# A change to a kernel

A Trainium2 kernel in raw Bass. Each change is traced through the code before it is run; then its result is given, and at the end why.

## The inputs

The reference program's inputs, by name, type and shape:

~~~text
x: float32 [4, 256, 256]
ctx_2048: float32 [4, 256, 256]
mask_BxS2_bk0: bool [4, 256]
L0_attn_Wq: float32 [256, 2048]
L0_attn_bq: float32 [2048]
L0_attn_Wk: float32 [256, 512]
L0_attn_bk: float32 [512]
L0_attn_Wv: float32 [256, 512]
L0_attn_bv: float32 [512]
L0_attn_Wo: float32 [2048, 256]
L0_attn_bo: float32 [256]
L0_ffn_c_fc: float32 [256, 1024]
L0_ffn_c_proj: float32 [256, 1024]
L1_attn_w_q: float32 [256, 256]
L1_attn_w_k: float32 [256, 256]
L1_attn_w_v: float32 [256, 256]
L1_attn_w_o: float32 [256, 256]
L1_xattn_wq: float32 [256, 256]
L1_xattn_bq: float32 [256]
L1_xattn_wkv: float32 [512, 256]
L1_xattn_bkv: float32 [512]
L1_xattn_wp: float32 [256, 256]
L1_xattn_bp: float32 [256]
L1_ffn_w1: float32 [1024, 256]
L1_ffn_b1: float32 [1024]
L1_ffn_w2: float32 [256, 1024]
L1_ffn_b2: float32 [256]
L2_attn_Wq: float32 [256, 256]
L2_attn_Wk: float32 [64, 256]
L2_attn_Wv: float32 [64, 256]
L2_attn_Wo: float32 [256, 256]
L2_ffn_router_w: float32 [8, 256]
L2_ffn_w1: float32 [8, 256, 64]
L2_ffn_w2: float32 [8, 64, 256]
L2_ffn_w3: float32 [8, 256, 64]
L3_attn_W_in: float32 [256, 1024]
L3_attn_conv_w: float32 [512, 1, 3]
L3_attn_conv_b: float32 [512]
L3_attn_W_x: float32 [512, 160]
L3_attn_W_dt: float32 [128, 512]
L3_attn_b_dt: float32 [512]
L3_attn_A_log: float32 [512, 16]
L3_attn_D: float32 [512]
L3_attn_W_out: float32 [512, 256]
L3_xattn_ln_w: float32 [256]
L3_xattn_ln_b: float32 [256]
L3_xattn_wq: float32 [2048, 256]
L3_xattn_wq_scale: float32 []
L3_xattn_q_in_scale: float32 [256]
L3_xattn_wqx: float32 [2048, 256]
L3_xattn_wqx_scale: float32 []
L3_xattn_qx_in_scale: float32 [256]
L3_xattn_wk: float32 [1024, 256]
L3_xattn_wk_scale: float32 []
L3_xattn_k_in_scale: float32 [256]
L3_xattn_wv: float32 [1024, 256]
L3_xattn_wv_scale: float32 []
L3_xattn_v_in_scale: float32 [256]
L3_xattn_w_kv_x: float32 [2048, 256]
L3_xattn_qln_w: float32 [128]
L3_xattn_qln_b: float32 [128]
L3_xattn_kln_w: float32 [128]
L3_xattn_kln_b: float32 [128]
L3_xattn_qxln_w: float32 [128]
L3_xattn_qxln_b: float32 [128]
L3_xattn_kxln_w: float32 [128]
L3_xattn_kxln_b: float32 [128]
L3_xattn_wproj: float32 [256, 4096]
L3_xattn_proj_w_scale: float32 []
L3_xattn_proj_in_scale: float32 []
L3_xattn_proj_smooth: float32 [4096]
L3_ffn_norm_w: float32 [256]
L3_ffn_router_w: float32 [32, 256]
L3_ffn_w1: float32 [32, 256, 256]
L3_ffn_w2: float32 [32, 128, 256]
L3_ffn_sg: float32 [256, 256]
L3_ffn_su: float32 [256, 256]
L3_ffn_sd: float32 [256, 256]
~~~

## The kernel

This version passes the check below. Parts that the changes do not touch are left out, as marked.

~~~python
from contextlib import ExitStack
import numpy as np
import concourse.bass as bass
from concourse import mybir
F32 = mybir.dt.float32
BF16 = mybir.dt.bfloat16
F16 = mybir.dt.float16
I32 = mybir.dt.int32
I16 = mybir.dt.int16
U8 = mybir.dt.uint8
ALU = mybir.AluOpType
ACT = mybir.ActivationFunctionType
AX = mybir.AxisListType
B, S, D, NT = 4, 256, 256, 8
# ... lines 15 to 18 left out
WKCOLS = 22580
# ... lines 20 to 49 left out
    def __init__(self, sem, base):
        self.sem, self.base, self.count = sem, base, 0
class Signals:
    LASTING = ("w ", "even norm", "odd norm", "stage done", "params", "more params", "constants", "steps", "out")
    def __init__(self, nc, ctx):
        self.nc, self.ctx, self.made, self.idle = nc, ctx, {}, []
# ... lines 56 to 61 left out
    def up(self, name, n=1):
        self[name].count += n
        return self[name].sem, n
# ... lines 65 to 69 left out
    def __init__(self, e, own):
        self.e, self.own, self.n, self.passed = e, own.sem, 0, {}
    def wait_ge(self, signal, value):
        sem, base = (self.own, 0) if signal is self.own else (signal.sem, signal.base)
        if value > 0 and base + value > self.passed.get(sem.name, 0):
            self.passed[sem.name] = base + value
            self.e.wait_ge(sem, base + value)
# ... lines 77 to 80 left out
    def __init__(self, mem, at, end):
        self.mem, self.at, self.end = mem, at, end
# ... lines 83 to 95 left out
    def ring(self, n, *shape, dt=F32):
        return [self.new(*shape, dt=dt) for _ in range(n)]
class Base:
    def __init__(self, mem, dram, out, sig):
        self.X, self.C, self.Cb, self.Z, self.W, self.K = mem[0:6]
        self.PS, self.dram, self.out, self.sig = mem[6], dram, out, sig
        self.ps = [self.PS[:, 512 * i:512 * i + 512] for i in range(8)]
# ... lines 103 to 124 left out
    def x(self, t):
        return self.X[:, t * 256:(t + 1) * 256]
    def p(self, name):
        at, n = PL[name]
        return self.C[:, at:at + n]
# ... lines 130 to 152 left out
        self.g, self.sig = g, g.sig
# ... lines 154 to 156 left out
        self.base = 8 * sum(1 for m in NORMS if m < n and m % 2 == n % 2)
        self.tbase = 8 * sum(1 for m in NORMS if m < n and m % 2 == n % 2 and NORMS[m][2])
        self.xn = mem[:, at:at + (512 if self.turned else 2048)].rearrange("p (t d) -> p t d", d=256)
        self.xnT = mem[:, at + 512:at + 2560].rearrange("p (k n) -> p k n", k=2) if self.turned else None
        self.st, self.mv, self.rs = (g.Z[:, zat + a:zat + a + m].rearrange("p (t c) -> p t c", t=8)
                                     for a, m in ((0, 48), (48, 16), (64, 8)))
    def stats(self, v, t):
        v.wait_ge(v.own, v.n)
        v.step(v.e.bn_stats(self.st[:, t, :], self.g.x(t)).then_inc(v.own, 1))
        v.wait_ge(v.own, v.n)
        v.e.bn_aggr(self.mv[:, t, :], self.st[:, t, :]).then_inc(*self.sig.up(self.name + " moments"))
    def rstd(self, p, t):
        p.wait_ge(self.sig[self.name + " moments"], self.base + t + 1)
        r = self.rs[:, t, :]
        p.step(p.e.tensor_scalar(r, self.mv[:, t, 1:2], 1e-5, None, ALU.add).then_inc(p.own, 1))
        p.wait_ge(p.own, p.n)
        p.e.tensor_tensor(r, r, self.g.mhalf, ALU.pow).then_inc(*self.sig.up(self.name + " rstd"))
# ... lines 174 to 178 left out
        to = self.xn[:, t % 2 if self.turned else t, :]
        v.e.tensor_scalar(to, self.g.x(t), self.mv[:, t, 0:1], self.rs[:, t, :], ALU.subtract,
                          ALU.mult).then_inc(*self.sig.up(self.name + " xn"))
    def turn(self, t, i, bank):
        t.wait_ge(self.sig[self.name + " xn"], self.base + i + 1)
        t.wait_ge(self.sig[self.name + " xnT"], self.tbase + i)
        t.e.transpose(bank[:, 0:128], self.xn[:, i % 2, 0:128], self.g.ident)
        t.e.transpose(bank[:, 128:256], self.xn[:, i % 2, 128:256], self.g.ident).then_inc(*self.sig.up(self.name + " turned"))
    def keep(self, a, i, bank):
        a.wait_ge(self.sig[self.name + " turned"], self.tbase + i + 1)
        a.e.activation(self.xnT[:, :, i * 128:(i + 1) * 128], bank[:, 0:256].rearrange("p (k n) -> p k n", k=2),
                       ACT.Copy).then_inc(*self.sig.up(self.name + " xnT"))
# ... lines 191 to 206 left out
    v.step(e.tensor_reduce(am, src, AX.X, ALU.max, apply_absolute_value=True).then_inc(v.own, 1))
# ... lines 208 to 218 left out
        self.g, self.sig = g, g.sig
# ... lines 220 to 229 left out
        L, sig = self.lanes, self.sig
# ... lines 231 to 239 left out
        L, sig, C = self.lanes, self.sig, self.g.C
# ... lines 241 to 279 left out
        sig = self.sig
# ... lines 281 to 293 left out
        g, sig, L, e = self.g, self.sig, self.lanes, v.e
# ... lines 295 to 341 left out
            e.scalar_tensor_tensor(self.dst, w, half, self.tmp, ALU.is_gt, ALU.subtract).then_inc(*sig.up("ternary"))
# ... lines 343 to 379 left out
    def pool(self, p):
        sig, L, e = self.sig, self.lanes, p.e
        for _ in range(36):
            yield
        cv, sv = (L[:, c:c + 2048].rearrange("p (g n) -> p g n", n=128) for c in (2048, 0))
        p.wait_ge(sig["ctx scale"], 1)
        p.wait_ge(sig["int8 turned"], 4)
        e.tensor_tensor(sv, cv, self.f_rc.unsqueeze(2).to_broadcast([128, 16, 128]), ALU.mult).then_inc(*sig.up("ctx scaled"))
class SplitWeights:
    FIRST, N = 26, 40
    def __init__(self, g):
        self.g, self.sig = g, g.sig
# ... lines 392 to 398 left out
    def part(self, n, i):
        return self.out[n % 3].bitcast(BF16)[:, i * 512:(i + 1) * 512]
# ... lines 401 to 404 left out
        g, sig = self.g, self.sig
# ... lines 406 to 414 left out
        g, sig, e = self.g, self.sig, a.e
# ... lines 416 to 430 left out
    def pool(self, p, s):
        sig, e = self.sig, p.e
        for n in self.at(s - 1):
            p.wait_ge(sig["split second"], n + 1)
            e.tensor_tensor(self.part(n, 2), self.w[n % 3], self.part(n, 1), ALU.subtract).then_inc(*sig.up("split third"))
        for n in self.at(s):
            p.wait_ge(sig["split first"], n + 1)
            e.tensor_tensor(self.w[n % 3], self.w[n % 3], self.part(n, 0), ALU.subtract).then_inc(*sig.up("split rest"))
class L0Attn:
    LEAD, N = 5, 64
    def __init__(self, g):
        self.g, self.sig, self.ps = g, g.sig, g.ps
        keep = Area(g.K, 21500, WKCOLS)
# ... lines 444 to 448 left out
        self.P, self.T, self.st = a.ring(4, 512), a.ring(3, 512), a.ring(5, 8)
        self.Q, self.Kt, self.V, self.O = a.ring(3, 4, 256), a.ring(3, 256), a.ring(4, 256), a.ring(4, 256)
    def sp(self, d):
        self.work.sp(d)
        for s in range(-self.LEAD, self.N + 30):
            self.split.sp(d, s)
    def pe(self, t):
        g, sig, ps, e = self.g, self.sig, self.ps, t.e
        Wq, Wk, Wv, Wo = g.wk("Wq0", 2), g.wk("Wk0", 2), g.wk("Wv0", 2), g.wk("Wo0", 16)
        xnT, base = g.norms[0].xnT, g.norms[0].tbase
# ... lines 459 to 526 left out
        g, sig, ps, e = self.g, self.sig, self.ps, v.e
        bq, bk, bv = g.p("bq0"), g.p("bk0"), g.p("bv0")
        sc = float(1.0 / np.sqrt(np.float32(128.0)))
        nx, work = g.norms[1], self.work.dve(v)
# ... lines 531 to 582 left out
        g, sig, ps, e = self.g, self.sig, self.ps, a.e
# ... lines 584 to 601 left out
        g, sig, e = self.g, self.sig, p.e
        nx, work = g.norms[1], self.work.pool(p)
# ... lines 604 to 620 left out
class L0Cross:
    PHASES = 18
    PE = (17, 13, 12, 8, 6, 2, 1)
# ... lines 624 to 627 left out
        self.g, self.sig, self.ps = g, g.sig, g.ps
# ... lines 629 to 633 left out
        self.rr, self.rq, self.rqT = a.ring(4, 1024), a.ring(3, 1024, dt=BF16), a.ring(3, 8, 128, dt=BF16)
# ... lines 635 to 638 left out
    def steps(self, order):
        for step in range(NT + self.PHASES - 1):
            for ph in order:
                if 0 <= step - ph < NT:
                    yield step - ph, ph
    def sp(self, d):
        self.g.load(d, "ctxT")
    def pe(self, t):
        g, sig, ps, e = self.g, self.sig, self.ps, t.e
        for i, ph in self.steps(self.PE):
# ... lines 649 to 693 left out
        g, sig, ps, e = self.g, self.sig, self.ps, v.e
        xn = g.norms[1].xn
# ... lines 696 to 706 left out
        for i, ph in self.steps(self.DVE):
# ... lines 708 to 764 left out
    def act(self, a):
        g, sig, ps, e = self.g, self.sig, self.ps, a.e
        for i, ph in self.steps(self.ACT):
# ... lines 768 to 777 left out
            elif ph == 8:
                for c in range(2):
                    a.wait_ge(sig["l0f hidden"], 2 * i + c + 1)
                    a.wait_ge(sig["l0f rows"], i - 3)
                    e.activation(self.rr[i % 4][:, c * 512:(c + 1) * 512], ps[3 + c][:, :], ACT.Relu,
                                 scale=self.s1).then_inc(*sig.up("relu"))
# ... lines 784 to 801 left out
    def pool(self, p):
        g, sig, e = self.g, self.sig, p.e
# ... lines 804 to 811 left out
        for i, ph in self.steps(self.POOL):
            if ph == 4:
                g.norms[2].rstd(p, i)
# ... lines 815 to 821 stand in the diff
        return self.nx, tile
    def __init__(self, g, a, spare):
        self.g, self.sig, self.ps = g, g.sig, g.ps
        self.per = self.PER // 4
        self.N = self.NB * self.per
        self.T = a.ring(2, 3, 512) if self.CAUSAL else a.ring(2, 4, 512)
        self.hi = a.ring(4, 512, dt=BF16)
        self.minus = {name: a.new(128, dt=BF16) for name in self.MINUS}
        self.V = [spare.new(2, self.VHEADS, 32) for _ in range(2)]
        self.quads, self.rows, self.rowsT, self.inv = a.ring(6, 256), a.ring(3, 256), a.ring(2, 2, 128), a.ring(2, 16)
        self.M, self.rest = a.ring(2, 2, 4, 2), a.ring(2, 16)
        self.Mq = a.ring(2, self.MROWS, 256, dt=BF16)
        self.ones, self.one = a.new(4, dt=BF16), a.new(1)
        self.nx = g.norms[self.NEXT]
        self.schedule()
    def schedule(self):
# ... lines 838 to 847 left out
        self.plan, self.number, self.made_rest, rest = {}, {}, {}, 0
        for u, (q, kind, n, c) in enumerate(sorted(at, key=lambda x: x[0])):
# ... lines 850 to 853 left out
        units = sorted((4 * self.per * b + q, kind, b, c) for b in range(self.NB) for kind, c, q in self.UNITS)
        self.units, self.index = {}, {}
        for u, (q, kind, b, c) in enumerate(units):
# ... lines 857 to 859 left out
        self.made, self.kept, count = {}, {}, {"act": 0, "dve": 0}
        for q in sorted(self.units):
            for u, kind, b, c, n in self.units[q]:
                who = self.levels(kind, b)[n][1]
                count[who] += 1
                self.made[u, n], self.kept[u, n] = len(self.made) + 1, (who, count[who])
        self.last = {self.index[kind, b, c]: len(self.levels(kind, b)) - 1 for q, kind, b, c in units}
        self.quarters = range(min(self.units), max(self.plan) + 6)
# ... lines 868 to 876 stand in the diff
        return self.g.p("rowm")[:, n:n + 1]
    def wait_part(self, eng, u, n):
        who, count = self.kept[u, n]
        eng.wait_ge(self.s("parts of " + who), count)
# ... lines 881 to 911 stand in the diff
                m = t.e.matmul(bank[:, i * 256:(i + 1) * 256], W[:, k, (c + i) * 128:(c + i + 1) * 128], x[:, k, b * 256:(b + 1) * 256],
                               start=i == 0 and k == 0, stop=k == 1, skip_group_check=True)
        return m
    def pe_scores(self, t, s, p):
# ... lines 916 to 920 left out
        if self.causal(b):
            for j in range(2):
                t.e.matmul(self.ps[j][:, :].rearrange("p (i n) -> p i n", n=256)[:, :, 0:128], self.g.identb,
                           self.g.maskb.rearrange("p (i n) -> p i n", i=1).to_broadcast([128, 2, 128]), start=True, stop=False,
                           skip_group_check=True)
        for q0, to, n in ((0, 0, 128), (128, 128, 256)) if self.causal(b) else ((0, 0, 256), (128, 256, 256)):
# ... lines 927 to 932 left out
    def pe_probabilities(self, t, s, p):
# ... lines 934 to 937 left out
        if self.causal(b):
            for j in range(2):
                t.e.matmul(self.ps[2 + j][:, 0:256].rearrange("p (i n) -> p i n", n=128), self.g.maskb,
                           self.g.identb.rearrange("p (i n) -> p i n", i=1).to_broadcast([128, 2, 128]), start=True, stop=False,
                           skip_group_check=True)
# ... lines 943 to 955 left out
    def probabilities(self, s, k, r):
        T = self.T[s % 2]
# ... lines 958 to 960 left out
    def pe_values(self, t, s):
# ... lines 962 to 967 left out
        for k in range(2):
            lo = 128 * k if self.causal(b) else 0
            for r in range(4):
                m = t.e.matmul(self.ps[4][32 * r:32 * r + 32, lo:256], self.V[b % 2][:, k, self.value_head(c, r), :],
                               self.probabilities(s, k, r), start=k == 0, stop=k == 1,
                               skip_group_check=True)
        m.then_inc(*self.up("quads"))
    def pe_rest(self, t, kind, n, c):
# ... lines 976 to 990 left out
        elif kind == "project":
            Wo = self.out_weights(t, n)
            t.wait_ge(self.s("kept"), self.number["flip", n, 0] + 1)
            for k in range(2):
                m = e.matmul(bank[:, 0:256], self.rowsT[n % 2][:, k, :], Wo[:, k, :], start=k == 0, stop=k == 1)
        else:
            nx, i = self.after(n)
# ... lines 998 to 1004 stand in the diff
            m = e.tensor_scalar(to, g.identb, self.MINUS[name] if name == "all" else self.mask(self.MINUS[name]), None, ALU.mult)
        m.then_inc(*self.up("minus"))
        e.tensor_reduce(self.one, g.p("sel")[:, 16:19], AX.X, ALU.max).then_inc(*self.up("constants"))
# ... lines 1008 to 1040 stand in the diff
    def part(self, u, kind, b, c, n):
        to = self.levels(kind, b)[n][0]
        if to == "hi":
            return self.hi[u % 3]
        if to == "mid":
            return self.hi[3]
        return (self.Q if kind == "q" else self.K)[b % self.SETS][to][:, c:c + 2, :].rearrange("p a n -> p (a n)")
    def copy_parts(self, eng, q, who):
        for u, kind, b, c, n in self.units.get(q, ()):
# ... lines 1050 to 1065 left out
    def maximum(self, v, s, p):
        e, to = v.e, self.M[s // 2 % 2][:, s % 2, 2 * p:2 * p + 2, :]
# ... lines 1068 to 1076 left out
    def keep_maximum(self, v, n):
        v.wait_ge(self.s("logits"), 4 * (n - 2) + 4)
        v.e.tensor_copy(self.R[n % 2], self.ps[7].bitcast(BF16)[:, 0:256]).then_inc(*self.up("kept"))
    def make_rows(self, v, tile, c):
# ... lines 1081 to 1085 left out
        v.wait_ge(self.s("rest"), self.made_rest.get(("flip", tile - 3, 0), 0))
# ... lines 1087 to 1089 left out
        v.wait_ge(self.s("kept"), self.number["turn", tile, c] + 1)
        self.after_rows(v, tile)
    def head_order(self, tile, c):
        return self.rows[tile % 3].rearrange("p (c g d) -> p c g d", c=4, g=4)
    def after_rows(self, v, tile):
# ... lines 1095 to 1144 stand in the diff
        p.wait_ge(self.s("rest"), self.made_rest.get(("max", n - 2, 0), 0))
        p.wait_ge(p.own, p.n)
# ... lines 1147 to 1161 left out
                    e.tensor_copy(to, left).then_inc(*self.up("parts"))
            p.wait_ge(p.own, p.n)
    def pool_after(self, p, tile):
        pass
    def wait_x(self, v, tile):
        pass
# ... lines 1168 to 1176 left out
    def parts(self, b, c, r, probabilities):
        Q, K = self.Q[b % self.SETS], self.K[b % self.SETS]
# ... lines 1179 to 1183 left out
class L1Heads(SmallHeads):
    PER, VHEADS, DV, PREPARED, SETS, MROWS, NB, CAUSAL = 16, 16, 16, 0, 3, 1, 2 * B, False
    UNITS = [("q", 0, -20), ("k", 0, -18), ("q", 2, -16), ("k", 2, -14), ("v", 0, -11), ("v", 1, -9)]
    MINUS = {"low": 0, "high": 1, "all": -1.0}
    LEVELS = {"q": [("hi", "act", "low"), (0, "dve", "low"), (1, "act", None)],
# ... lines 1189 to 1195 stand in the diff
        self.am, self.ax = a.new(NT, 3), a.new(NT, 3)
        self.Q = [[a.new(4, 256, dt=BF16) for _ in range(2)] for _ in range(self.SETS)]
        self.K = [[a.new(4, 256, dt=BF16) for _ in range(3)] for _ in range(self.SETS)]
        self.R = a.ring(2, 256, dt=BF16)
    def causal(self, b):
        return b < B
    def levels(self, kind, b):
        if kind == "v":
            return [("v", "act" if b < B else "dve", None)]
        return self.LEVELS[kind]
    def after(self, tile):
# ... lines 1207 to 1219 stand in the diff
            return nx.apply(v, i)
        v.wait_ge(self.sig[nx.name + " turned"], nx.tbase + i - 1)
        v.wait_ge(self.sig[nx.name + " rstd"], nx.base + i + 1)
        v.wait_ge(self.sig[nx.name + " moments"], nx.base + i + 1)
        to = nx.xn[:, i % 2, :]
# ... lines 1225 to 1227 left out
    def pool_after(self, p, tile):
        nx, i = self.after(tile)
        if tile >= NT:
            return
        p.wait_ge(self.sig[nx.name + " xn"], nx.base + i + 1)
        p.e.tensor_tensor(self.g.x(i), self.g.x(i), self.g.p("bp1"), ALU.add).then_inc(*self.up("biased"))
    def wait_x(self, v, tile):
        if tile >= NT:
            v.wait_ge(self.s("biased"), tile - NT + 1)
    def wait_rows(self, t, tile):
        t.wait_ge(self.s("quantised"), tile - NT + 1)
# ... lines 1239 to 1246 left out
            v.wait_ge(self.s("rest"), self.made_rest["flip", tile - 2, 0])
            chain_int8_rows(v, self.quantised[tile % 2], self.rows[tile % 3], *(self.am[:, tile - NT, c:c + 1] for c in range(3)),
                            self.up("quantised"))
    def unit(self, t, kind, b, c, bank):
# ... lines 1251 to 1256 left out
        if kind == "q" and over:
            nx = g.norms[4]
# ... lines 1259 to 1267 left out
    def copy_part(self, eng, u, kind, b, c, n, bank):
# ... lines 1269 to 1274 left out
        to, bias = self.part(u, kind, b, c, n), g.p("bq1" if kind == "q" else "bk1")
        for i in range(2):
            cs, bc = slice(i * 256, (i + 1) * 256), bias[:, c + i:c + i + 1]
            if self.levels(kind, b)[n][1] == "act":
                m = e.activation(to[:, cs], bank[:, cs], ACT.Identity, bias=bc)
            else:
                m = e.tensor_scalar(to[:, cs], bank[:, cs], bc, None, ALU.add)
# ... lines 1282 to 1321 stand in the diff
                t.wait_ge(sig["l1f hidden rows"], i + 1)
                t.wait_ge(sig["l1f hidden kept"], i)
                pb = ps[3].bitcast(BF16)
                for k in range(8):
                    m = e.transpose(pb[:, k * 128:(k + 1) * 128], self.rg[i % 3][:, k * 128:(k + 1) * 128], g.identb)
                m.then_inc(*sig.up("l1f hidden turned"))
# ... lines 1328 to 1342 stand in the diff
                v.wait_ge(sig["odd norm xn"], g.norms[5].base + i + 1)
                v.step(e.bn_stats(s0[:, 0:6], xn[:, i, :]).then_inc(v.own, 1))
                v.wait_ge(v.own, v.n)
                e.bn_aggr(s0[:, 12:14], s0[:, 0:6]).then_inc(*sig.up("l1f moments"))
            elif ph == 1:
# ... lines 1348 to 1350 left out
                e.tensor_scalar(c0[:, 2:3], c0[:, 0:1], 1.0 / 127.0, self.s1, ALU.mult, ALU.mult).then_inc(*sig.up("l1f factor"))
            elif ph == 3:
                v.wait_ge(sig["l1f factor"], i + 1)
# ... lines 1354 to 1360 stand in the diff
                v.wait_ge(sig["l1f hidden rows"], i - 2)
                self.rows(v, H, s1, c1, T, ALU.add)
# ... lines 1363 to 1374 left out
    def rows(self, v, src, st, sc, tmp, shift=ALU.subtract):
# ... lines 1376 to 1380 left out
        v.step(e.tensor_scalar(sc[:, 0:1], sc[:, 0:1], 1e-5, None, ALU.max).then_inc(v.own, 1))
        v.wait_ge(v.own, v.n)
        v.step(e.reciprocal(sc[:, 1:2], sc[:, 0:1]).then_inc(v.own, 1))
# ... lines 1384 to 1392 stand in the diff
                                    scale=self.sc[:, i, 0, 1:2]).then_inc(a.own, 1))
                a.wait_ge(a.own, a.n)
                a.wait_ge(sig["l1f turned"], i - 2)
                e.activation(self.rq[i % 3], self.r1[i % 2], ACT.Identity, bias=g.back_rnd).then_inc(*sig.up("l1f rows"))
# ... lines 1397 to 1403 stand in the diff
                a.step(e.activation(self.rh[i % 4], self.rh[i % 4], ACT.Gelu, accum_out=self.st[:, i, 1, 0:1]).then_inc(a.own, 1))
                a.wait_ge(a.own, a.n)
                a.step(e.activation(self.st[:, i, 1, 12:13], self.st[:, i, 1, 0:1], ACT.Copy, scale=-1.0 / 1024.0).then_inc(a.own, 1))
# ... lines 1407 to 1409 left out
            elif ph == 5:
                a.wait_ge(sig["l1f scaled"], i + 1)
                a.wait_ge(sig["l1f hidden turned"], i - 2)
                T = self.rt[i % 3]
                a.step(e.activation(T, T, ACT.Identity, bias=g.rnd, scale=self.sc[:, i, 1, 1:2]).then_inc(a.own, 1))
                a.wait_ge(a.own, a.n)
                e.activation(self.rg[i % 3], self.rt[i % 3], ACT.Identity, bias=g.back_rnd).then_inc(*sig.up("l1f hidden rows"))
            elif ph == 6:
                a.wait_ge(sig["l1f hidden turned"], i + 1)
                a.wait_ge(sig["l1f out"], i - 2)
# ... lines 1420 to 1429 stand in the diff
                p.step(e.tensor_scalar(s0[:, 14:15], s0[:, 13:14], 1e-5, None, ALU.add).then_inc(p.own, 1))
                p.wait_ge(p.own, p.n)
                e.tensor_tensor(s0[:, 14:15], s0[:, 14:15], g.mhalf, ALU.pow).then_inc(*sig.up("l1f rstd"))
                p.wait_ge(sig["odd norm xn"], g.norms[5].base + i + 1)
# ... lines 1434 to 1441 left out
class L2Attn(SmallHeads):
    PER, VHEADS, DV, CAUSAL, QUANT, NEXT, WO, PREPARED, SETS, MROWS = 32, 8, 8, True, False, 7, "wo2", 0, 2, 2
    UNITS = [("k", 0, -24), ("q", 0, -22), ("q", 2, -18), ("q", 4, -16), ("q", 6, -14), ("v", 0, -11), ("v", 1, -9)]
# ... lines 1445 to 1448 left out
    SCALE = float(1.0 / np.sqrt(np.float32(8.0)))
    def __init__(self, g):
        a = Area(g.K, 0, 17460)
# ... lines 1452 to 1458 stand in the diff
        d.e.dma_start(self.g.kv_parts, self.g.parts[16:24].rearrange("b p n -> p b n")).then_inc(*self.sig.up("w kv parts", 16))
    def unit(self, t, kind, b, c, bank):
        g, e = self.g, t.e
        xnT = g.norms[6].xnT
        g.loaded(t, "wq2")
        if kind != "v":
            return self.project(t, g.wk("wq2" if kind == "q" else "wk2", 2), xnT, c, b, bank)
        for k in range(2):
            m = e.matmul(bank[:, 0:64], xnT[:, k, (2 * b + c) * 128:(2 * b + c + 1) * 128], g.wk("wv2", 2)[:, k, :],
# ... lines 1468 to 1480 left out
    def parts(self, b, c, r, probabilities):
        Q, K = self.Q[b % 2], self.K[b % 2]
        second = K[2] if probabilities else K[1]
# ... lines 1484 to 1489 left out
    def keep_maximum(self, v, n):
        b, c = divmod(2 * n, self.per)
        Q2 = self.Q[b % 2][1][:, c:c + 2, :].rearrange("p c n -> p (c n)")
        v.e.scalar_tensor_tensor(Q2, Q2, self.mask(4), self.ps[7].bitcast(BF16)[:, 0:512], ALU.mult,
# ... lines 1494 to 1499 stand in the diff
        self.g, self.sig, self.ps = g, g.sig, g.ps
        a = Area(g.K, 0, 17460)
        self.ctx, self.cT = a.new(8, 256), a.new(2, 1024)
        self.bytes = a.new(256).bitcast(U8)
        self.m, self.mm, self.va = a.new(4, 256), a.new(4, 256), a.new(4)
        self.S, self.P, self.T, self.st = a.ring(3, 256), a.ring(3, 256), a.ring(3, 2, 128), a.new(NT, 4)
    def steps(self):
        for step in range(NT + self.PHASES - 1):
            for t in range(max(0, step - self.PHASES + 1), min(NT, step + 1)):
                yield t, step - t
    def sp(self, d):
        g, sig = self.g, self.sig
        d.e.dma_start(self.ctx.rearrange("p a b -> p (a b)"), g.dram["ctx"]).then_inc(*sig.up("l2c ctx", 16))
        d.e.dma_start(self.cT.rearrange("p a b -> p (a b)"), g.dram["ctxT"]).then_inc(*sig.up("l2c ctxT", 16))
        d.e.dma_start(self.bytes, g.dram["mask"].partition_broadcast(128)).then_inc(*sig.up("l2c mask", 16))
    def pe(self, t):
        g, sig, ps, e = self.g, self.sig, self.ps, t.e
        xnT = g.norms[7].xnT
        for i, ph in self.steps():
# ... lines 1519 to 1542 left out
        g, sig, ps, e = self.g, self.sig, self.ps, v.e
# ... lines 1544 to 1548 left out
        for i, ph in self.steps():
# ... lines 1550 to 1576 left out
        g, sig, ps, e = self.g, self.sig, self.ps, a.e
        for i, ph in self.steps():
# ... lines 1579 to 1591 left out
    def pool(self, p):
        for i, ph in self.steps():
            if ph == 6:
                self.g.norms[8].rstd(p, i)
# ... lines 1596 to 1598 left out
        self.g, self.sig, self.ps = g, g.sig, g.ps
# ... lines 1600 to 1605 left out
        self.r1, self.re, self.r3 = (a.ring(8, 512, dt=BF16) for _ in range(3))
# ... lines 1607 to 1615 left out
    def sp(self, d):
        pass
# ... lines 1618 to 1759 left out
    def pool(self, p):
        p.e.memset(self.ext[:, :, 8:14], PAD).then_inc(*self.sig.up("l2m padded"))
        p.e.memset(self.sel[:, :, 2:8], PAD).then_inc(*self.sig.up("l2m padded"))
        for i, tile, pair in (z for n in range(28) for z in self.routed(n - 2)):
            if pair == 3:
                self.g.norms[9].rstd(p, tile)
# ... lines 1766 to 1799 left out
    def sp(self, d):
        pass
# ... lines 1802 to 2075 left out
    def pool(self, p):
        sig, e = self.sig, p.e
        for xp in self.xp:
            for c in (0, 257):
                e.memset(xp[:, :, c:c + 1], 0.0).then_inc(*sig.up("m edges"))
        for a in self.a:
            for c in (0, 256):
                e.memset(a[:, c:c + 1], 0.0).then_inc(*sig.up("m edges"))
# ... lines 2084 to 2115 left out
    def unit(self, s):
        if 0 <= s < self.N:
            yield (s, *divmod(s, 4))
# ... lines 2119 to 2901 left out
def layout(i):
# ... lines 2903 to 2955 left out
    for n, c in WEIGHTS:
# ... lines 2957 to 2963 stand in the diff
             "w11", "w21")
    def __init__(self, g):
        self.g, self.sig = g, g.sig
    def sp(self, d):
# ... lines 2968 to 2991 left out
    def pool(self, p):
        p.wait_ge(self.sig["constants"], 5)
        for t in range(NT):
            self.g.norms[0].rstd(p, t)
    def pe(self, t):
        t.wait_ge(self.sig["constants"], 5)
        t.wait_ge(self.sig["params"], 16)
        for i in range(NT):
            self.g.norms[0].turn(t, i, self.g.ps[7])
    def act(self, a):
        a.wait_ge(self.sig["constants"], 5)
        a.wait_ge(self.sig["params"], 16)
        for i in range(NT):
            self.g.norms[0].keep(a, i, self.g.ps[7])
def program(nc, dram, out, first=0, last=12):
    with ExitStack() as ctx:
        mem = [ctx.enter_context(nc.sbuf_tensor(n, [128, c], dt)) for n, c, dt in
               (("X", 2048, F32), ("C", PCOLS, F32), ("Cb", 256, BF16), ("Z", 200, F32), ("W", WCOLS, F32), ("K", WKCOLS, F32))]
        mem.append(ctx.enter_context(nc.psum_tensor("ps", [128, 4096], F32)))
# ... lines 3011 to 3069 left out
~~~

## The check

Each version is built for the chip and then run in the instruction-level simulator with its race detector on. The run must end, and the outputs must be finite and agree with the reference within bounds. A version can fail by a data race, a semaphore race, a deadlock, NaN or inf, wrong values, a read of memory that it has not written, or a refusal by the build. The simulator fills memory that was never written with NaN and refuses most reads of bytes that still belong to an earlier tile.

## Change 1, to the kernel above

~~~diff
--- before.py
+++ after.py
@@ -815,7 +815,7 @@
             elif ph == 15:
                 g.norms[3].rstd(p, i)
 class SmallHeads:
-    LEAD, NB = 3, B
+    LEAD, NB, NAME = 3, B, "heads "
     def causal(self, b):
         return self.CAUSAL
     def after(self, tile):
@@ -868,9 +868,9 @@
     def levels(self, kind, b):
         return self.LEVELS[kind]
     def s(self, name):
-        return self.sig["heads " + name]
+        return self.sig[self.NAME + name]
     def up(self, name):
-        return self.sig.up("heads " + name)
+        return self.sig.up(self.NAME + name)
     def row(self, r):
         return slice(32 * r, 32 * r + 32)
     def mask(self, n):
@@ -881,31 +881,30 @@
     def wait_unit(self, eng, kind, b, c):
         u = self.index[kind, b, c]
         self.wait_part(eng, u, self.last[u])
-    def pe(self, t):
-        for q in self.quarters:
-            s, p, second = q // 4, q % 4 // 2, q % 2
-            if not second and 0 <= s + self.LEAD < self.N:
-                self.pe_scores(t, s + self.LEAD, p)
-            if second and 0 <= s < self.N:
-                self.pe_probabilities(t, s, p)
-            for u, kind, b, c, n in self.units.get(q, ()):
-                if n == 0:
-                    if u >= 2:
-                        self.wait_part(t, u - 2, self.last[u - 2])
-                    m = self.unit(t, kind, b, c, self.ps[5 + u % 2])
-                else:
-                    self.wait_part(t, u, n - 1)
-                    t.wait_ge(self.s("minus"), 1)
-                    m = t.e.matmul(self.ps[5 + u % 2][:, :], self.minus[self.levels(kind, b)[n - 1][2]], self.part(u, kind, b, c, n - 1),
-                                   start=False, stop=True, skip_group_check=True)
-                m.then_inc(*self.up("unit"))
-            if q % 4 == 1 and 0 <= s - 1 < self.N:
-                self.pe_values(t, s - 1)
-            for kind, b, c, u in self.plan.get(q, ()):
-                t.wait_ge(self.s("kept"), u)
-                m = self.pe_rest(t, kind, b, c)
-                if kind != "norm":
-                    m.then_inc(*self.up("rest"))
+    def pe_at(self, t, q):
+        s, p, second = q // 4, q % 4 // 2, q % 2
+        if not second and 0 <= s + self.LEAD < self.N:
+            self.pe_scores(t, s + self.LEAD, p)
+        if second and 0 <= s < self.N:
+            self.pe_probabilities(t, s, p)
+        for u, kind, b, c, n in self.units.get(q, ()):
+            if n == 0:
+                if u >= 2:
+                    self.wait_part(t, u - 2, self.last[u - 2])
+                m = self.unit(t, kind, b, c, self.ps[5 + u % 2])
+            else:
+                self.wait_part(t, u, n - 1)
+                t.wait_ge(self.s("minus"), 1)
+                m = t.e.matmul(self.ps[5 + u % 2][:, :], self.minus[self.levels(kind, b)[n - 1][2]], self.part(u, kind, b, c, n - 1),
+                               start=False, stop=True, skip_group_check=True)
+            m.then_inc(*self.up("unit"))
+        if q % 4 == 1 and 0 <= s - 1 < self.N:
+            self.pe_values(t, s - 1)
+        for kind, b, c, u in self.plan.get(q, ()):
+            t.wait_ge(self.s("kept"), u)
+            m = self.pe_rest(t, kind, b, c)
+            if kind != "norm":
+                m.then_inc(*self.up("rest"))
     def project(self, t, W, x, c, b, bank):
         for i in range(2):
             for k in range(2):
@@ -998,7 +997,7 @@
             nx.turn(t, i, bank)
             return None
         return m
-    def dve(self, v):
+    def dve_begin(self, v):
         g, e = self.g, v.e
         v.wait_ge(self.s("prepared"), self.PREPARED)
         for name, to in self.minus.items():
@@ -1008,33 +1007,34 @@
         for i in range(2):
             m = e.tensor_reduce(self.ones[:, i:i + 1], g.p("sel")[:, 3 * i:3 * i + 3], AX.X, ALU.max)
         m.then_inc(*self.up("constants"))
-        for q in self.quarters:
-            s, p, second = q // 4, q % 4 // 2, q % 2
-            if not second and 0 <= s + self.LEAD < self.N:
-                self.maximum(v, s + self.LEAD, p)
-            self.copy_parts(v, q, "dve")
-            if q % 4 == 1 and 0 <= s - 1 < self.N:
-                v.wait_ge(self.s("quads"), s)
-                if s - 1 >= 6:
-                    v.wait_ge(self.s("rest"), self.made_rest["turn", (s - 7) // self.per * 2 + 1, (s - 7) % self.per // 4])
-                e.tensor_copy(self.quads[(s - 1) % 6], self.ps[4][:, 0:256]).then_inc(*self.up("quad kept"))
-            for kind, n, c, u in self.plan.get(q, ()):
-                v.wait_ge(self.s("rest"), self.made_rest[kind, n, c] if kind != "norm" else 0)
-                if kind == "max":
-                    self.keep_maximum(v, n)
-                elif kind == "turn":
-                    self.make_rows(v, n, c)
-                elif kind == "flip" and n % 2:
-                    e.tensor_copy(self.rowsT[1], self.ps[7][:, 0:256].rearrange("p (k n) -> p k n", k=2)).then_inc(*self.up("kept"))
-                elif kind == "project":
-                    nx, i = self.after(n)
-                    self.wait_x(v, n)
-                    e.tensor_tensor(g.x(i), self.ps[7][:, 0:256], g.x(i), ALU.add).then_inc(*self.up("kept"))
-                    v.wait_ge(self.s("kept"), u + 1)
-                    nx.stats(v, i)
-            for kind, n, c, u in self.plan.get(q - 4, ()):
-                if kind == "project":
-                    self.apply_next(v, n)
+    def dve_at(self, v, q):
+        g, e = self.g, v.e
+        s, p, second = q // 4, q % 4 // 2, q % 2
+        if not second and 0 <= s + self.LEAD < self.N:
+            self.maximum(v, s + self.LEAD, p)
+        self.copy_parts(v, q, "dve")
+        if q % 4 == 1 and 0 <= s - 1 < self.N:
+            v.wait_ge(self.s("quads"), s)
+            if s - 1 >= 6:
+                v.wait_ge(self.s("rest"), self.made_rest["turn", (s - 7) // self.per * 2 + 1, (s - 7) % self.per // 4])
+            e.tensor_copy(self.quads[(s - 1) % 6], self.ps[4][:, 0:256]).then_inc(*self.up("quad kept"))
+        for kind, n, c, u in self.plan.get(q, ()):
+            v.wait_ge(self.s("rest"), self.made_rest[kind, n, c] if kind != "norm" else 0)
+            if kind == "max":
+                self.keep_maximum(v, n)
+            elif kind == "turn":
+                self.make_rows(v, n, c)
+            elif kind == "flip" and n % 2:
+                e.tensor_copy(self.rowsT[1], self.ps[7][:, 0:256].rearrange("p (k n) -> p k n", k=2)).then_inc(*self.up("kept"))
+            elif kind == "project":
+                nx, i = self.after(n)
+                self.wait_x(v, n)
+                e.tensor_tensor(g.x(i), self.ps[7][:, 0:256], g.x(i), ALU.add).then_inc(*self.up("kept"))
+                v.wait_ge(self.s("kept"), u + 1)
+                nx.stats(v, i)
+        for kind, n, c, u in self.plan.get(q - 4, ()):
+            if kind == "project":
+                self.apply_next(v, n)
     def apply_next(self, v, n):
         nx, i = self.after(n)
         nx.apply(v, i)
@@ -1095,50 +1095,52 @@
         pass
     def turned_rows(self, tile):
         return self.rows[tile % 3]
-    def act(self, a):
+    def act_begin(self, a):
         e = a.e
         a.wait_ge(self.s("prepared"), self.PREPARED)
-        for q in self.quarters:
-            s, p, second = q // 4, q % 4 // 2, q % 2
-            if second and 0 <= s < self.N:
-                a.wait_ge(self.s("logits"), 2 * s + p + 1)
-                a.wait_ge(self.s("quads"), s - 1)
-                made = self.g.PS[:, 1024:2048].rearrange("p (j n) -> p j n", j=2)
-                if not self.causal(s // self.per):
-                    to = self.T[s % 2][:, 2 * p:2 * p + 2, :]
-                else:
-                    made = made[:, :, 0:384].rearrange("p j (k n) -> p j k n", k=3)
-                    to = self.T[s % 2][:, 0:3, 256 * p:256 * p + 256].rearrange("p k (j n) -> p j k n", j=2)
-                e.activation(to, made, ACT.Exp, scale=self.SCALE).then_inc(*self.up("exp"))
-            self.copy_parts(a, q, "act")
-            for kind, n, c, u in self.plan.get(q, ()):
-                if kind == "flip" and n % 2 == 0:
-                    a.wait_ge(self.s("rest"), self.made_rest[kind, n, c])
-                    e.activation(self.rowsT[0], self.ps[7][:, 0:256].rearrange("p (k n) -> p k n", k=2),
-                                 ACT.Copy).then_inc(*self.up("kept"))
-                elif kind == "norm":
-                    nx, i = self.after(n)
-                    nx.keep(a, i, self.ps[7])
-                    a.wait_ge(self.sig[nx.name + " xnT"], nx.tbase + i + 1)
-                    e.nop().then_inc(*self.up("kept"))
-    def pool(self, p):
+    def act_at(self, a, q):
+        e = a.e
+        s, p, second = q // 4, q % 4 // 2, q % 2
+        if second and 0 <= s < self.N:
+            a.wait_ge(self.s("logits"), 2 * s + p + 1)
+            a.wait_ge(self.s("quads"), s - 1)
+            made = self.g.PS[:, 1024:2048].rearrange("p (j n) -> p j n", j=2)
+            if not self.causal(s // self.per):
+                to = self.T[s % 2][:, 2 * p:2 * p + 2, :]
+            else:
+                made = made[:, :, 0:384].rearrange("p j (k n) -> p j k n", k=3)
+                to = self.T[s % 2][:, 0:3, 256 * p:256 * p + 256].rearrange("p k (j n) -> p j k n", j=2)
+            e.activation(to, made, ACT.Exp, scale=self.SCALE).then_inc(*self.up("exp"))
+        self.copy_parts(a, q, "act")
+        for kind, n, c, u in self.plan.get(q, ()):
+            if kind == "flip" and n % 2 == 0:
+                a.wait_ge(self.s("rest"), self.made_rest[kind, n, c])
+                e.activation(self.rowsT[0], self.ps[7][:, 0:256].rearrange("p (k n) -> p k n", k=2),
+                             ACT.Copy).then_inc(*self.up("kept"))
+            elif kind == "norm":
+                nx, i = self.after(n)
+                nx.keep(a, i, self.ps[7])
+                a.wait_ge(self.sig[nx.name + " xnT"], nx.tbase + i + 1)
+                e.nop().then_inc(*self.up("kept"))
+    def pool_begin(self, p):
         e = p.e
         for V in self.V:
             e.memset(V[:, :, :, self.DV:self.DV + 1], 1.0).then_inc(*self.up("constants"))
             e.memset(V[:, :, :, self.DV + 1:32], 0.0).then_inc(*self.up("constants"))
         for Mq in self.Mq:
             p.step(e.memset(Mq, 0.0).then_inc(p.own, 1))
-        for q in self.quarters:
-            s = q // 4
-            if q % 4 == 0 and 0 <= s + self.LEAD < self.N and (s + self.LEAD) % 2:
-                self.maximum_parts(p, (s + self.LEAD) // 2)
-            for kind, n, c, u in self.plan.get(q, ()):
-                if kind == "project":
-                    nx, i = self.after(n)
-                    nx.rstd(p, i)
-            for kind, n, c, u in self.plan.get(q - 4, ()):
-                if kind == "project":
-                    self.pool_after(p, n)
+    def pool_at(self, p, q):
+        e = p.e
+        s = q // 4
+        if q % 4 == 0 and 0 <= s + self.LEAD < self.N and (s + self.LEAD) % 2:
+            self.maximum_parts(p, (s + self.LEAD) // 2)
+        for kind, n, c, u in self.plan.get(q, ()):
+            if kind == "project":
+                nx, i = self.after(n)
+                nx.rstd(p, i)
+        for kind, n, c, u in self.plan.get(q - 4, ()):
+            if kind == "project":
+                self.pool_after(p, n)
     def maximum_parts(self, p, n):
         e, M, rest, Mq = p.e, self.M[n % 2], self.rest[n % 2], self.Mq[n % 2]
         p.wait_ge(self.s("maximum"), 4 * n + 4)
@@ -1189,7 +1191,7 @@
               "k": [(0, "act", "high"), (1, "dve", "all"), (2, "act", None)]}
     SCALE, NEXT = 0.25, 5
     def __init__(self, g):
-        a, spare, more = Area(g.K, 0, WKCOLS), Area(g.W, 11264, 14336), Area(g.W, 2048, 4096)
+        a, spare, more = Area(g.K, 0, 17460), Area(g.W, 11264, 14336), Area(g.W, 2048, 4096)
         super().__init__(g, a, spare)
         self.wqv = more.new(2, 512)
         self.quantised = spare.ring(2, 256)
@@ -1207,13 +1209,12 @@
         return (self.g.norms[4], tile) if tile < NT else (self.g.norms[5], tile - NT)
     def sp(self, d):
         pass
-    def act(self, a):
-        m = None
+    def act_begin(self, a):
         for r in range(2):
             m = a.e.activation(self.wqv.rearrange("p k (h r d) -> p (k h) r d", r=2, d=16)[:, :, r, :],
                                self.g.w("wq1x").rearrange("p (k h d) -> p (k h) d", k=2, d=16), ACT.Copy)
         m.then_inc(*self.up("prepared"))
-        super().act(a)
+        super().act_begin(a)
     def apply_next(self, v, tile):
         nx, i = self.after(tile)
         if tile >= NT:
@@ -1282,40 +1283,41 @@
         return m
 class L1Ffn:
     PHASES = 14
-    def __init__(self, g):
-        self.g, self.sig, self.ps = g, g.sig, g.ps
-        a = Area(g.K, 0, 20020)
-        self.st, self.sc = a.new(NT, 2, 16), a.new(NT, 2, 4)
-        self.r1, self.rq, self.rqT = a.ring(2, 256), a.ring(3, 256, dt=BF16), a.ring(3, 2, 128, dt=BF16)
-        self.rh, self.rt = a.ring(4, 1024), a.ring(3, 1024)
-        self.squares = a.new(1024, dt=BF16)
-        self.rg, self.rgT = a.ring(3, 1024, dt=BF16), a.ring(3, 8, 128, dt=BF16)
+    def __init__(self, g, heads):
+        self.g, self.sig, self.ps, self.heads = g, g.sig, g.ps, heads
+        a, b, c = Area(g.W, 4096, 9216), Area(g.W, 14336, 19456), Area(g.K, 17460, 20020)
+        self.rh = a.ring(4, 1024)
+        self.st, self.sc, self.r1 = a.new(NT, 2, 16), a.new(NT, 2, 4), a.ring(2, 256)
+        self.rt, self.squares, self.rg = b.ring(3, 1024), b.new(1024, dt=BF16), b.ring(3, 1024, dt=BF16)
+        self.rq, self.rqT, self.rgT = c.ring(3, 256, dt=BF16), c.ring(3, 2, 128, dt=BF16), c.ring(3, 8, 128, dt=BF16)
         (w1, self.s1), (w2, self.s2) = g.tern["w11"], g.tern["w21"]
         self.w1, self.w2 = w1.rearrange("p (k n) -> p k n", k=2), w2.rearrange("p (k n) -> p k n", k=8)
-    def steps(self):
-        for step in range(NT + self.PHASES - 1):
-            for t in range(max(0, step - self.PHASES + 1), min(NT, step + 1)):
-                yield t, step - t
-    def sp(self, d):
+    STEPS = NT + PHASES - 1
+    def tiles(self, step):
+        return [(t, step - t) for t in range(max(0, step - self.PHASES + 1), min(NT, step + 1))]
+    def sp(self, d, heads):
+        d.wait_ge(heads.s("unit"), len(heads.made))
         for name in ("wq2", "wk2", "wv2", "wo2"):
             self.g.load(d, name)
-    def pe(self, t):
+    def pe_at(self, t, step):
         g, sig, ps, e = self.g, self.sig, self.ps, t.e
-        t.wait_ge(sig["w ternary"], 64)
-        for i, ph in self.steps():
+        for i, ph in self.tiles(step):
             if ph == 2:
                 t.wait_ge(sig["l1f rows"], i + 1)
                 t.wait_ge(sig["l1f kept"], i)
-                pb = ps[0].bitcast(BF16)
+                t.wait_ge(self.heads.s("exp"), 2 * self.heads.N)
+                pb = ps[2].bitcast(BF16)
                 for k in range(2):
                     m = e.transpose(pb[:, k * 128:(k + 1) * 128], self.rq[i % 3][:, k * 128:(k + 1) * 128], g.identb)
                 m.then_inc(*sig.up("l1f turned"))
             elif ph == 3:
+                t.wait_ge(sig["w ternary"], 64)
                 t.wait_ge(sig["l1f kept"], i + 1)
                 t.wait_ge(sig["l1f biased"], 2 * i)
+                t.wait_ge(self.heads.s("maximum"), 2 * self.heads.N)
                 for c in range(2):
                     for k in range(2):
-                        m = e.matmul(ps[1 + c][:, :], self.rqT[i % 3][:, k, :], self.w1[:, k, c * 512:(c + 1) * 512],
+                        m = e.matmul(ps[c][:, :], self.rqT[i % 3][:, k, :], self.w1[:, k, c * 512:(c + 1) * 512],
                                      start=k == 0, stop=k == 1)
                     m.then_inc(*sig.up("l1f hidden"))
             elif ph == 6:
@@ -1328,15 +1330,17 @@
             elif ph == 7:
                 t.wait_ge(sig["l1f hidden kept"], i + 1)
                 t.wait_ge(sig["l1f x"], i)
+                t.wait_ge(self.heads.s("quad kept"), self.heads.N)
                 for j in range(8):
                     m = e.matmul(ps[4][:, 0:256], self.rgT[i % 3][:, j, :], self.w2[:, j, :], start=j == 0, stop=j == 7)
                 m.then_inc(*sig.up("l1f out"))
             elif ph == 11:
-                g.norms[6].turn(t, i, ps[5])
-    def dve(self, v):
+                t.wait_ge(self.heads.s("kept"), len(self.heads.number))
+                g.norms[6].turn(t, i, ps[7])
+    def dve_at(self, v, step):
         g, sig, ps, e = self.g, self.sig, self.ps, v.e
         xn = g.norms[5].xn
-        for i, ph in self.steps():
+        for i, ph in self.tiles(step):
             s0, s1, c0, c1 = self.st[:, i, 0, :], self.st[:, i, 1, :], self.sc[:, i, 0, :], self.sc[:, i, 1, :]
             H, T = self.rh[i % 4], self.rt[i % 3]
             if ph == 0:
@@ -1354,7 +1358,7 @@
                 for c in range(2):
                     v.wait_ge(sig["l1f hidden"], 2 * i + c + 1)
                     cs = slice(c * 512, (c + 1) * 512)
-                    e.scalar_tensor_tensor(H[:, cs], ps[1 + c][:, :], c0[:, 2:3], g.p("b1f")[:, cs], ALU.mult,
+                    e.scalar_tensor_tensor(H[:, cs], ps[c][:, :], c0[:, 2:3], g.p("b1f")[:, cs], ALU.mult,
                                            ALU.add).then_inc(*sig.up("l1f biased"))
             elif ph == 5:
                 v.wait_ge(sig["l1f hidden rstd"], i + 1)
@@ -1384,9 +1388,9 @@
         v.wait_ge(v.own, v.n)
         v.step(e.tensor_scalar(sc[:, 1:2], sc[:, 1:2], 127.0, None, ALU.mult).then_inc(v.own, 1))
         v.wait_ge(v.own, v.n)
-    def act(self, a):
+    def act_at(self, a, step):
         g, sig, ps, e = self.g, self.sig, self.ps, a.e
-        for i, ph in self.steps():
+        for i, ph in self.tiles(step):
             if ph == 1:
                 a.wait_ge(sig["l1f factor"], i + 1)
                 a.step(e.activation(self.r1[i % 2], self.r1[i % 2], ACT.Identity, bias=g.rnd,
@@ -1397,7 +1401,7 @@
             elif ph == 2:
                 a.wait_ge(sig["l1f turned"], i + 1)
                 a.wait_ge(sig["l1f hidden"], 2 * i - 4)
-                e.activation(self.rqT[i % 3], ps[0].bitcast(BF16)[:, 0:256].rearrange("p (k n) -> p k n", k=2),
+                e.activation(self.rqT[i % 3], ps[2].bitcast(BF16)[:, 0:256].rearrange("p (k n) -> p k n", k=2),
                              ACT.Copy).then_inc(*sig.up("l1f kept"))
             elif ph == 3:
                 a.wait_ge(sig["l1f biased"], 2 * i + 2)
@@ -1420,10 +1424,10 @@
                 e.activation(self.rgT[i % 3], ps[3].bitcast(BF16)[:, 0:1024].rearrange("p (k n) -> p k n", k=8),
                              ACT.Copy).then_inc(*sig.up("l1f hidden kept"))
             elif ph == 11:
-                g.norms[6].keep(a, i, ps[5])
-    def pool(self, p):
+                g.norms[6].keep(a, i, ps[7])
+    def pool_at(self, p, step):
         g, sig, e = self.g, self.sig, p.e
-        for i, ph in self.steps():
+        for i, ph in self.tiles(step):
             s0, s1 = self.st[:, i, 0, :], self.st[:, i, 1, :]
             if ph == 0:
                 p.wait_ge(sig["l1f moments"], i + 1)
@@ -1452,7 +1456,11 @@
         super().__init__(g, a, a)
         self.Q = [[a.new(8, 256, dt=BF16) for _ in range(2)] for _ in range(self.SETS)]
         self.K = [[a.new(2, 256, dt=BF16) for _ in range(3)] for _ in range(self.SETS)]
+    NAME = "heads of 8 "
     def sp(self, d):
+        nx = self.g.norms[6]
+        d.wait_ge(self.sig[nx.name + " xnT"], nx.tbase + NT)
+        d.wait_ge(self.sig["l1f x"], NT)
         for name in ("e1", "e3", "e2", "Win", "Wx", "Wdt", "Wout", "wkx3", "wvx3"):
             self.g.load(d, name)
         self.g.parts_stored(d, 24)
@@ -1494,6 +1502,89 @@
                                  ALU.add).then_inc(*self.up("kept"))
     def head_order(self, tile, c):
         return self.rows[tile % 3][:, c * 128:(c + 1) * 128].rearrange("p (g c d) -> p c g d", g=4, c=4)
+class Layers:
+    EARLY = {124: 0, 126: 1, 129: 2, 132: 3, 136: 4, 140: 5, 145: 6}
+    BESIDE = 12
+    def __init__(self, g):
+        self.g, self.sig = g, g.sig
+        self.heads = L1Heads(g)
+        self.ffn = L1Ffn(g, self.heads)
+        self.attn = L2Attn(g)
+    def order(self):
+        for q in self.heads.quarters:
+            yield "heads", q
+            if q in self.EARLY:
+                yield "ffn", self.EARLY[q]
+        first, behind = max(self.EARLY.values()) + 1, list(self.attn.quarters)
+        for step in range(first, self.ffn.STEPS):
+            yield "ffn", step
+            if step >= self.BESIDE:
+                for q in behind[3 * (step - self.BESIDE):3 * (step - self.BESIDE) + 3]:
+                    yield "attn", q
+        for q in behind[3 * (self.ffn.STEPS - self.BESIDE):]:
+            yield "attn", q
+    def heads_ended(self, eng):
+        h, nx = self.heads, self.g.norms[5]
+        eng.wait_ge(h.s("rest"), max(h.made_rest.values()))
+        eng.wait_ge(h.s("kept"), len(h.number))
+        eng.wait_ge(h.s("quads"), h.N)
+        eng.wait_ge(h.s("quad kept"), h.N)
+        eng.wait_ge(h.s("logits"), 2 * h.N)
+        eng.wait_ge(h.s("exp"), 2 * h.N)
+        eng.wait_ge(h.s("unit"), len(h.made))
+        eng.wait_ge(h.s("parts"), h.N // 2)
+        eng.wait_ge(h.s("quantised"), NT)
+        eng.wait_ge(self.sig[nx.name + " xn"], nx.base + NT)
+    def sp(self, d):
+        self.heads.sp(d)
+        self.ffn.sp(d, self.heads)
+        self.attn.sp(d)
+    def pe(self, t):
+        for stage, n in self.order():
+            if stage == "heads":
+                self.heads.pe_at(t, n)
+            elif stage == "ffn":
+                self.ffn.pe_at(t, n)
+            else:
+                if n == self.attn.quarters[0]:
+                    self.heads_ended(t)
+                self.attn.pe_at(t, n)
+    def dve(self, v):
+        self.heads.dve_begin(v)
+        for stage, n in self.order():
+            if stage == "heads":
+                self.heads.dve_at(v, n)
+            elif stage == "ffn":
+                self.ffn.dve_at(v, n)
+            else:
+                if n == self.attn.quarters[0]:
+                    self.heads_ended(v)
+                    self.attn.dve_begin(v)
+                self.attn.dve_at(v, n)
+    def act(self, a):
+        self.heads.act_begin(a)
+        for stage, n in self.order():
+            if stage == "heads":
+                self.heads.act_at(a, n)
+            elif stage == "ffn":
+                self.ffn.act_at(a, n)
+            else:
+                if n == self.attn.quarters[0]:
+                    self.heads_ended(a)
+                    self.attn.act_begin(a)
+                self.attn.act_at(a, n)
+    def pool(self, p):
+        self.heads.pool_begin(p)
+        for stage, n in self.order():
+            if stage == "heads":
+                self.heads.pool_at(p, n)
+            elif stage == "ffn":
+                self.ffn.pool_at(p, n)
+            else:
+                if n == self.attn.quarters[0]:
+                    self.heads_ended(p)
+                    self.attn.pool_begin(p)
+                self.attn.pool_at(p, n)
 class L2Cross:
     PHASES = 12
     def __init__(self, g):
@@ -2957,7 +3048,7 @@
         out[n] = fold(w[n]) if w[n].shape[0] != 128 else w[n]
         assert out[n].shape == (128, c), (n, out[n].shape)
     return {k: np.ascontiguousarray(v) for k, v in out.items()}
-STAGES = [(1, L0Attn), (3, L0Cross), (5, L1Heads), (6, L1Ffn), (7, L2Attn), (8, L2Cross), (9, L2Moe),
+STAGES = [(1, L0Attn), (3, L0Cross), (7, Layers), (8, L2Cross), (9, L2Moe),
           (10, L3Attn), (11, L3Cross), (12, L3Moe)]
 class Start:
     FIRST = ("Wk0", "Wv0", "Wq0", "Wo0", "cfc", "cproj", "wq1", "wk1", "wv1", "wo1", "wq1x", "wk1x", "wv1x", "wp1x",
~~~

### Trace

1. Hunks in order.
- `SmallHeads` gains `NAME`; `s` and `up` use it.
- `pe` becomes `pe_at(t, q)`.
- `dve`, `act` and `pool` become `*_begin` plus `*_at`.
- `L1Heads` area in K shrinks to 0..17460; its `act` becomes `act_begin`.
- `L1Ffn` takes `heads`, moves buffers to W 4096..9216, W 14336..19456 and K 17460..20020. Banks: first transpose 0 to 2, hidden 1,2 to 0,1, norm 6 turn 5 to 7. It gains waits on heads signals.
- `L1Ffn.sp` waits for all heads units before loading `wq2`, `wk2`, `wv2`, `wo2`.
- `L2Attn` gets `NAME = "heads of 8 "` and two waits in `sp`.
- New `Layers` interleaves the three; `STAGES` replaces three entries by one.

2. Names. Do the counts of `L1Heads` and `L2Attn` mix? `"heads "` against `"heads of 8 "`: the strings give separate entries, so each count starts at 0. `act_begin` in `L1Heads` still increments "prepared" and then calls `super().act_begin`. `dve_begin` defines its own `g, e`. Closed.

3. Space in K for `L1Heads`, in fp32 columns: T 2·4·512 = 4096, hi 1024, minus 192, quads 1536, rows 768, rowsT 512, inv, M and rest 96, Mq 256, ones and one 3, am and ax 48, Q 3·2·512 = 3072, K 3·3·512 = 4608, R 256. The sum is 16467, or 65868 bytes of 69840. It fits. Ffn: a = 4096+256+64+512 = 4928 of 5120; b = 3072+512+1536 = 5120 of 5120, exact; c = 384+384+1536 = 2304 of 2560. These fit, and c lies beyond both head areas. Whether the W ranges are free of live weights depends on lines that are left out.

4. PSUM while heads finish. Phase 2 writes `ps[2]` after `exp >= 2*N` = 64; `exp` rises twice per s for 32 values of s, so banks 2 and 3 have been read. Phase 3 writes banks 0 and 1 after `maximum >= 64`; `maximum_parts` uses 4n+4 per pair of s, hence 2 per s, 64 in all. Phase 7 writes bank 4 after `quad kept >= 32`. Phase 11 writes bank 7 after all `kept`. These waits are tied to completions of the readers, so the four handovers close.

5. Does an early ffn wait block heads? At quarter 136, step 4 reaches phase 2 of tile 2, and phase 2 of tile 0 comes at step 2, quarter 129. The last `pe_probabilities` is at q = 127 (s = 31, p = 1), already issued. ACT issues its last exp at q = 127 as well. The last `pe_values` is at q = 129, before the ffn step of that quarter; DVE copies bank 4 at the same q. No cycle appears here. The exact end of `quarters` depends on the plan, whose lines are left out.

6. Order of attention beside ffn. `BESIDE = 12`: after ffn step 12 come `behind[0:3]`. For `L2Attn`, `UNITS` begins at `("k", 0, -24)`, `per` = 8, and units are at `32*b + q`, so `quarters[0]` = -24. Step 12 is followed by -24, -23, -22. Step 16 is followed by -12, -11, -10, the first scores. Ffn phase 3 of tile 7 is at step 10, phase 7 at step 14, so banks 0, 1 and 4 are past their ffn writers by then. Banks 5 and 6 were released by the heads' "parts of act" and "parts of dve", and ffn does not use them now.

7. Inputs of the first attention unit. `L2Attn.unit` prints `xnT = g.norms[6].xnT`, `g.loaded(t, "wq2")`, then `return self.project(...)`. `project` reads `x[:, k, b * 256:(b + 1) * 256]`; for b = 0 that is columns 0..255, the turned tiles 0 and 1. Neither function has a wait on the norm's "xnT". Who writes tile 1? `keep(a, 1, ps[7])` on ACT, in ffn phase 11, at step 12.

8. Could another wait on PE cover it? At step 12 PE takes t = 0 (phase 12), then t = 1 (phase 11): `g.norms[6].turn(t, 1, ps[7])`. It waits `xnT >= tbase + 1`, which covers only keep of tile 0. Next, t = 5 phase 7 waits "l1f hidden kept" 6, met by ACT in step 11, "l1f x" 5, a DVE result, and "quad kept". Then t = 6 phase 6 waits "l1f hidden rows" 7, which ACT makes for tile 6 in phase 5 at step 11, and "l1f hidden kept" 6, again step 11. Nothing on ACT from step 12 is awaited. Can "l1f x" 5 imply keep of tile 1? The printed `apply_next` form for a norm with two xn slots waits for "turned", a PE count, not for "xnT"; no printed DVE wait leads to that keep.

9. `heads_ended(t)` follows: rest, kept, quads, quad kept, logits, exp, unit, parts, quantised, all of `L1Heads`, and `xn` of `norms[5]`. Norm 6 is absent. `pe_at(-24)`: s = -6, so no scores or probabilities; unit u = 0, n = 0, and `if u >= 2` is false, so no `wait_part`. `loaded` is given only `wq2`, the weight loads that SP starts after the heads' "unit" count. Its body is left out, but nothing printed ties those loads to the norm.

10. `L2Attn.sp` does wait `xnT >= tbase + NT`, but that holds back SP before e1, e3 and so on; PE waits for none of them here. Formerly `L2Attn` was a separate entry in `STAGES`, and "stage done" in `LASTING` names a lasting signal between stages; inside one `Layers` no such point stands between ffn and attention.

11. Result by hand: ACT writes xnT[:, :, 128:256] only after the turn completes on PE, while PE's next matmul of unit k, b = 0 reads those columns with no wait on that write. The Trainium skill's architecture page says engines run in parallel and synchronize only through semaphores. The read and the write are unordered. From step 13 the turn of tile 2 waits `xnT >= tbase + 2`, which covers later units; b = 1 starts at q = 8, index 32, after all 27 quarters placed beside ffn. The `q` unit of -22 also falls before step 13, but at -23 PE waits by `wait_part` for a copy that ACT makes after `keep` of tile 1; so the exposed one is the unit of -24.

12. Bank 7 afterwards: norm 6 turns run at steps 11 to 18, and attention's first "max" into bank 7 falls a little after q = -12, step 16 or 17. Waits inside `pe_rest` are left out, so this stays open as a second possible overlap.

13. Weighing. Space, names and the heads-to-ffn bank handovers hold. The fault met first is the read of norm 6's tile 1 at quarter -24 against ACT's `keep`, open on every schedule as no printed wait joins them. Stale values would follow from it, but the race detector should meet the unordered pair first. The forecast is a data race.

Verdict before the run: it fails with a data race (chance of passing: 14 in 100).

### Result

The version failed with a data race.

~~~text
RaceCondition: Single-core race (core 0)
READ(K) without proper synchronization with prior op WRITE(K) which is Activation instruction #636, but this READ is only synchronized with Activation instructions through #635.
Prior Instruction I-12105 : ACT Activation wait:S[s28_even_norm_turned]>=18 out=[dt.float32@K_set+20660:[[22580, 128], [1024, 2], [1, 128]]] in=[dt.float32@ps_set+3584:[[4096, 128], [1, 256]], 0, 1, 0] func=ActivationFunctionType.Copy  update:S[s27_even_norm_xnT]++1
Current Instruction I-7653 :  PE Matmult wait:S[s48_l0_values]>=136 out=[dt.float32@ps_set+2560:[[4096, 128], [1, 256]]] in=[dt.float32@K_set+20532:[[22580, 128], [1, 256]], dt.float32@W_set+2048:[[25088, 128], [1, 128]]] start_tensor_calc=True stop_tensor_calc=False tile_size=(128, 128) tile_position=(0, 0) 
~~~

## Trying a fix

Steps 7 to 9 found it: Activation's write at K_set+20660 is `keep` of tile 1 (turned>=18), and PE reads K_set+20532, 256 columns. `L2Attn.unit` must wait for both tiles. Step 12's bank 7 handover, likely unguarded too, needs all eight keeps before `pe_rest`.

~~~diff
--- before.py
+++ after.py
@@ -1469,4 +1469,5 @@
         g, e = self.g, t.e
         xnT = g.norms[6].xnT
+        t.wait_ge(self.sig[g.norms[6].name + " xnT"], g.norms[6].tbase + 2 * b + 2)
         g.loaded(t, "wq2")
         if kind != "v":
@@ -1549,4 +1550,7 @@
                 if n == self.attn.quarters[0]:
                     self.heads_ended(t)
+                if n in self.attn.plan:
+                    nx = self.g.norms[6]
+                    t.wait_ge(self.sig[nx.name + " xnT"], nx.tbase + NT)
                 self.attn.pe_at(t, n)
     def dve(self, v):
~~~

The unit wait orders both tiles' keeps before the read; tile 1's turn precedes quarter -24 on PE, and batch 1 starts at 8, after every turn. The bank wait is safe if the first planned work follows quarter -6, hence step 18; an earlier plan would deadlock. Left-out layouts and waits, especially weight loads over buffers still read and other stage handovers, may hide a second race. Chance of passing: 60 in 100.

The patched version passed the check.

The pass confirms that the wait in `unit` cures the reported race; no chip run was made. It also shows that the second wait does not deadlock, so no planned work came before tile 7's turn was issued. That hunk was not tested alone: "likely unguarded too" guessed at left-out plan lines and waits, and stays unproven. The interleaving is kept; early units are held only until their two tiles are copied.

## Why change 1 failed

The deciding rule is the Trainium skill's architecture overview: engines synchronize only through semaphores. The place of ffn step 12 before quarter -24 in `order` therefore orders nothing between ACT and PE, and a turn finished on PE does not show that ACT's copy of it has landed. In the kernel before the change, ffn and attention were separate stages; what ordered this pair is in left-out lines, likely the stage boundary. A chip could multiply old bytes too; not run.

The trace in hindsight. The forecast was right, by the real cause. Steps 7 to 9 and 11 decided it, and they hold.

Step 12's "step 16 or 17" for the first "max" was a guess at left-out plan lines, and it is false. Tile 7's turn is issued in step 18, and the patched PE waits for its copy before any planned work, so planned work before step 18 would have deadlocked. The message does not settle the rest of that bank 7 doubt. The patched version waits for all eight norm 6 copies from the first quarter with planned work on, and it passed. Whether the failing version had that overlap is not shown. Step 10 on the former stage boundary and step 3 on live weights in W also rested on left-out lines.

To carry over. When stages once run one after the other are interleaved, check that a wait, or a chain of waits, orders each first read of the later stage after every earlier write of the bytes it covers, and each first write after the earlier accesses to its bytes; here a two-tile matmul read needed the second tile's copy, not just the first's.
